# A change to a kernel

A Trainium2 kernel in raw Bass for eight cores. Each change is traced through the code before it is run; then its result is given, and at the end why.

## The inputs

From the reference program:

~~~python
kernel_name = 'mk_seq_postln_d1_jaxref_1024_54949a'
def setup_inputs(seed: int = 0):
    np.random.seed(seed)
    _w = jnp.asarray
    def _L0_attn_setup():
        import jax, jax.numpy as jnp
        import numpy as np
        DT = 1.0
        N_HEAD = 16
        key = jax.random.key(seed)
        ks = jax.random.split(key, 10)
        B, T, D = (2, 2048, 1024)
        s = 1.0 / np.sqrt(D)
        return {'x': jax.random.normal(ks[0], (B, T, D), dtype=jnp.float32), 'Wq': jax.random.uniform(ks[1], (D, D), jnp.float32, -s, s), 'bq': jnp.zeros((D,), jnp.float32), 'Wk': jax.random.uniform(ks[2], (D, D), jnp.float32, -s, s), 'bk': jnp.zeros((D,), jnp.float32), 'Wv': jax.random.uniform(ks[3], (D, D), jnp.float32, -s, s), 'bv': jnp.zeros((D,), jnp.float32), 'Wo': jax.random.uniform(ks[4], (D, D), jnp.float32, -s, s), 'bo': jnp.zeros((D,), jnp.float32), 'alpha': jnp.float32(0.01)}
    _L0_attn_in = _L0_attn_setup()
    def _L0_ffn_setup():
        import jax, jax.numpy as jnp
        import numpy as np
        BLOCK = 16
        _GRID = jnp.array([0.0, 0.5, 1.0, 1.5, 2.0, 3.0, 4.0, 6.0], dtype=jnp.float32)
        _MID = jnp.array([0.25, 0.75, 1.25, 1.75, 2.5, 3.5, 5.0], dtype=jnp.float32)
        def fp4_quant_dequant(x):
            shape = x.shape
            xb = x.reshape(shape[:-1] + (shape[-1] // BLOCK, BLOCK))
            scale = jnp.max(jnp.abs(xb), axis=-1, keepdims=True) / 6.0
            scale = jnp.maximum(scale, jnp.float32(1e-12))
            xn = xb / scale
            idx = jnp.searchsorted(_MID, jnp.abs(xn))
            q = _GRID[idx] * jnp.sign(xn) * scale
            return q.reshape(shape)
        def fp4_linear(x, w):
            xq = fp4_quant_dequant(x)
            wq = fp4_quant_dequant(w)
            return jnp.einsum('bsk,nk->bsn', xq, wq)
        key = jax.random.key(seed)
        k1, k2, k3, k4 = jax.random.split(key, 4)
        H, I = (1024, 2816)
        x = jax.random.normal(k1, (4, 4096, H), dtype=jnp.float32)
        w_gate = jax.random.normal(k2, (I, H), dtype=jnp.float32) * 0.02
        w_up = jax.random.normal(k3, (I, H), dtype=jnp.float32) * 0.02
        w_down = jax.random.normal(k4, (H, I), dtype=jnp.float32) * 0.02
        return {'x': x, 'w_gate': w_gate, 'w_up': w_up, 'w_down': w_down}
    _L0_ffn_in = _L0_ffn_setup()
    _d = {
        "L0_attn_x": _L0_attn_in["x"],
        "L0_attn_Wq": _L0_attn_in["Wq"],
        "L0_attn_bq": _L0_attn_in["bq"],
        "L0_attn_Wk": _L0_attn_in["Wk"],
        "L0_attn_bk": _L0_attn_in["bk"],
        "L0_attn_Wv": _L0_attn_in["Wv"],
        "L0_attn_bv": _L0_attn_in["bv"],
        "L0_attn_Wo": _L0_attn_in["Wo"],
        "L0_attn_bo": _L0_attn_in["bo"],
        "L0_attn_alpha": _L0_attn_in["alpha"],
        "L0_ffn_w_gate": _L0_ffn_in["w_gate"],
        "L0_ffn_w_up": _L0_ffn_in["w_up"],
        "L0_ffn_w_down": _L0_ffn_in["w_down"],
    }
    _x0 = _d["L0_attn_x"]
    _d["L0_attn_x"] = jax.random.normal(jax.random.fold_in(jax.random.key(seed), 1), (8, 2048, 1024), dtype=_x0.dtype)
    del _x0
    return _d
~~~

## The kernel

This version passes the check below. Parts that the changes do not touch are left out, as marked.

~~~python
import numpy as np
import concourse.bass as bass
import concourse.mybir as mybir
from concourse.bass_utils import run_bass_kernel_spmd
from contextlib import ExitStack
F32 = mybir.dt.float32
BF16 = mybir.dt.bfloat16
U16 = mybir.dt.uint16
AF = mybir.ActivationFunctionType
ALU = mybir.AluOpType
AX = mybir.AxisListType
T = 2048
D = 1024
NP = 8
NTT = T // 128
NCT = D // 128
QC = 512
NQC = T // QC
I_FF = 2816
HF = I_FF // 2
NIT = I_FF // 128
# ... lines 22 to 30 left out
class Tok:
    def __init__(self, sem, at, seq):
        self.sem = sem
        self.at = at
        self.seq = seq
        self.val = None
class Prog:
# ... lines 38 to 41 left out
        self.seq = 0
    def op(self, eng, at, fn, waits=(), sem=None, k=1, signal=True):
        self.seq += 1
        if sem is None and signal:
            sem = self.own[eng]
        tok = Tok(sem, at, self.seq) if sem is not None else None
        waits = [t for t in waits if t is not None]
        for t in waits:
            assert (t.at, t.seq) < (at, self.seq), (eng, t.at, at)
        self.ops[eng].append((at, self.seq, fn, waits, sem, k, tok))
        return tok
    def finish(self):
        for eng in self.ENGS:
            self.ops[eng].sort(key=lambda o: (o[0], o[1]))
            for (_, _, _, _, sem, k, tok) in self.ops[eng]:
                if sem is not None:
                    sem.n += k
                    tok.val = sem.n
    def emit(self, eng, e):
        done = {}
        for (_, _, fn, waits, sem, k, _) in self.ops[eng]:
            need = {}
            for t in waits:
                if t.val > need.get(t.sem, (0,))[0]:
                    need[t.sem] = (t.val, t.sem.h)
# ... lines 67 to 71 left out
            if sem is not None:
                i.then_inc(sem.h, k)
def build_program():
# ... lines 75 to 90 left out
    out_h = dram("out", [T, D], F32, "ExternalOutput")
    x1_d = dram("x1_scr", [T, D], F32, "Internal")
    x1q_d = dram("x1q_scr", [T, D], BF16, "Internal")
    hq_d = dram("hq_scr", [T, I_FF], BF16, "Internal")
    wgs_d = dram("wg_scr", [NIT, 128, D], BF16, "Internal")
    wus_d = dram("wu_scr", [NIT, 128, D], BF16, "Internal")
# ... lines 97 to 99 left out
    with es:
        for e, n in (("tensor", "sT"), ("vector", "sV"), ("scalar", "sA"), ("gpsimd", "sG")):
            p.own[e] = Sem(nc, es, n)
        sem = lambda n: Sem(nc, es, n)
        sems = lambda n, k: [Sem(nc, es, f"{n}{i}") for i in range(k)]
        BASE = 16384
        KB = 1024
        def sb(name, cols, dt, off):
            size = cols * (4 if dt == F32 else 2)
            assert off % 32 == 0 and BASE + off + size <= 229344, (name, off, size)
            return nc.alloc_sbuf_tensor_at(name, [128, cols], dt, offset=BASE + off).ap()
        O_C = 0
# ... lines 112 to 126 stand in the diff
        bvb = sb("bvb", D, F32, O_C + 5 * KB)
        tab = sb("tab", 1944, F32, O_C + 9 * KB)
        xT = sb("xTs", NCT * T, BF16, O_X).rearrange("p (q c t) -> p q c t", q=NQC, t=QC)
        attnT = sb("attnT", NP * T, BF16, O_AT).rearrange("p (c t) -> p c t", t=T)
# ... lines 131 to 149 stand in the diff
        qr = sb("qr", 88, F32, O_QZ + 22528)
        qs = sb("qs", 88, F32, O_QZ + 22880)
        ring = [sb(f"ring{i}", D, F32, O_X + 4 * KB * i) for i in range(4)]
        wo = sb("wos", NCT * D, BF16, O_X + 16 * KB).rearrange("p (c d) -> p c d", d=D)
        wdT = sb("wdT", NIT * D, BF16, O_X + 20 * KB).rearrange(
            "p (q i d) -> p q i d", i=NIT, d=128)
        wgT = sb("wgT", NIT * D, BF16, O_R1).rearrange("p (n c i) -> p n c i", c=NCT, i=128)
        wuT = sb("wuT", NIT * D, BF16, O_R1 + 44 * KB).rearrange(
            "p (n c i) -> p n c i", c=NCT, i=128)
        O_Z = O_R1 + 88 * KB
        hb = [sb(f"hb{i}", HF, F32, O_Z + 5632 * i) for i in range(3)]
        hq = [sb(f"hq{i}", HF, BF16, O_Z + 16896 + 2816 * i) for i in range(2)]
        hqT = [sb(f"hqT{i}", I_FF, BF16, O_Z + 22528 + 5632 * i).rearrange(
# ... lines 163 to 170 stand in the diff
        fr = sb("fr", 88, F32, O_C + 15 * KB)
# ... lines 172 to 179 stand in the diff
        TE, DV, AC, PO, SP = "tensor", "vector", "scalar", "gpsimd", "sync"
        op = p.op
        def quant_chain(src, xn, o, F, r, s):
            nb = F // 16
# ... lines 184 to 186 left out
            hi = xn.bitcast(U16)[:, 1::2]
            u = o.bitcast(U16)
            k = F / 1024.0
            return [
                (1.22 * k, lambda e: e.tensor_reduce(
                    out=r, in_=blk(src), axis=AX.X, op=ALU.max, apply_absolute_value=True)),
                (0.22, lambda e: e.tensor_scalar(
                    out=s, in0=r, scalar1=S_MUL, scalar2=S_MIN, op0=ALU.mult, op1=ALU.max)),
                (0.56 * k, lambda e: e.reciprocal(out=r, in_=s)),
                (1.23 * k, lambda e: e.scalar_tensor_tensor(
                    out=blk(xn), in0=blk(src), scalar=X_MUL, in1=bc(r),
                    op0=ALU.mult, op1=ALU.mult)),
                (0.69 * k, lambda e: e.tensor_scalar(
                    out=u, in0=hi, scalar1=32.0, scalar2=None, op0=ALU.add)),
# ... lines 201 to 206 left out
        d_x = sems("dX", 4)
        d_w = sems("dW", 2)
        d_v = sem("dWV")
        t_x, t_w, t_v = {}, {}, {}
        def load_x(c, a):
            t_x[c] = op(PO, a, lambda e: e.dma_start(
                out=xT[:, c], in_=xT_h[c].rearrange("p (c t) -> p c t", t=QC)),
                sem=d_x[c], k=16)
        def load_qk(hp, a, free):
            s = hp % 2
            for w, h in ((0, wq_h), (1, wk_h)):
                t_w[hp] = op(PO, a, lambda e, w=w, h=h: e.dma_start(
                    out=wqk[s][w], in_=h[hp].rearrange("p (c m) -> p c m", m=128)),
                    [free], sem=d_w[s], k=16)
        def load_v(g, a, free):
            t_v[g] = op(PO, a, lambda e: e.dma_start(
# ... lines 223 to 228 left out
        load_x(2, -100)
        load_x(3, -99)
        load_qk(1, -98, None)
        d_c = sem("dC")
# ... lines 233 to 240 stand in the diff
        for r0 in (0, 32):
            t_o = op(SP, -96, lambda e, r0=r0: e.dma_start(
                out=bof[r0:r0 + 1, :], in_=bo_h), [t_x[0]], sem=d_o, k=16)
        iota = lambda c0, pat, base, cm: op(
            PO, -97, lambda e: e.iota(out=tab[:, c0[0]:c0[1]], pattern=pat, base=base,
                                      channel_multiplier=cm,
                                      allow_small_or_imprecise_dtypes=True))
        iota((0, 896), [[1, 896]], -384, -1)
        iota((896, 1408), [[1, 512]], 0, 0)
        iota((1408, 1920), [[-1, 512]], 511, 0)
# ... lines 251 to 257 stand in the diff
        t1 = op(DV, -95.5, lambda e: e.tensor_scalar(
            out=aneg, in0=aneg, scalar1=-1.0, scalar2=None, op0=ALU.mult), [t_c])
        t2 = op(DV, -95.5, lambda e: e.scalar_tensor_tensor(
            out=tab, in0=tab, scalar=-1.0, in1=tab, op0=ALU.mult, op1=ALU.max), [t_i])
        t3 = op(AC, -95, lambda e: e.activation(
            out=tab, in_=tab, func=AF.Exp, scale=aneg[:, 0:1]), [t1, t2])
        t_tab = op(DV, -94, lambda e: e.tensor_scalar(
            out=tab[:, 896:1920], in0=tab[:, 896:1920], scalar1=0.125, scalar2=None,
            op0=ALU.mult), [t3])
        toep = tab[:, 0:896]
        strB = tab[:, 896:1408]
# ... lines 269 to 281 stand in the diff
        W0 = 2.6
        def at(u, j):
            x = 16 * u + j
            if x < 0:
                return x
            return x * W0 if x < 16 else 16 * W0 + (x - 16)
# ... lines 288 to 316 stand in the diff
        pfree = [([], -1e9), ([], -1e9)]
# ... lines 318 to 323 stand in the diff
        av_last = {}
        sd_exp = [None, None]
        sd_n = [0]
        sd_list, exp_put = [], set()
        def put_proj(job, keys):
            kind, a_, b_ = job
# ... lines 330 to 332 left out
            pt = sc_ps[2][:, bank * 512:(bank + 1) * 512]
            if kind == "V":
                g, tt = a_, b_
                need = [t_x[tt // 4], t_v[g]]
            else:
                hp, c = a_, b_
                need = [t_x[c], t_w[hp]]
            tok = None
            kk = fa + 0.02
            for i in range(NCT):
                kk = max(kk, keys[i])
                if kind == "V":
                    fn = lambda e, i=i: e.matmul(
                        out=pt, lhsT=xT[:, tt // 4, i, (tt % 4) * 128:(tt % 4 + 1) * 128],
                        rhs=wvs[:, i, :], start=(i == 0), stop=(i == NCT - 1))
                else:
                    w = wqk[hp % 2][0 if kind == "Q" else 1]
                    fn = lambda e, i=i, w=w: e.matmul(
                        out=pt, lhsT=w[:, i, :], rhs=xT[:, c, i, :],
                        start=(i == 0), stop=(i == NCT - 1))
                last = i == NCT - 1
                tok = op(TE, kk, fn, ft + need if i == 0 else [], signal=last)
# ... lines 355 to 385 stand in the diff
            proj_last["all"] = tok
            if kind == "Q" and c == 3 and hp + 2 < NP:
# ... lines 388 to 427 stand in the diff
                f = op(DV, km, lambda e: e.tensor_tensor(
# ... lines 429 to 435 stand in the diff
                s_tok[(u, j)] = (f, SD[n], n, km, None)
            else:
                s_tok[(u, j)] = (tok, pt, None, k0, buf)
                free_at[buf] = 1e9
        pt_n = [0]
        pt_free = [None] * PTR
        evac = {}
        norm = {}
        ex_last = [-50.0]
        av_at = [-50.0]
        def put_exp(u, j):
            hp, qc = units[u]
            kt = tiles[u][j]
            exp_put.add((u, j))
            tok, src, n, a0, buf = s_tok[(u, j)]
            k0 = max(ex_last[0] + 0.02, at(u, j) + 1.0, a0 + 0.05)
            ri = pt_n[0] % PTR
            pt_n[0] += 1
            if pt_free[ri] is not None:
                k0 = max(k0, pt_free[ri].at + 0.02)
            ex_last[0] = k0
            if n is not None:
                scl = 1.0
            elif kt < 4 * qc:
                m = 4 * qc - kt
                scl = sclB[:, m - 1:m]
            else:
                m = kt - 4 * qc - 4
                scl = sclA[:, m:m + 1]
            f = op(AC, k0, lambda e: e.activation(
                out=PT[ri], in_=src, func=AF.Exp, scale=scl), [tok, pt_free[ri], t_tab])
            if n is not None:
                sd_exp[n] = f
            else:
# ... lines 470 to 508 stand in the diff
        xi = 0
        def drain(cond):
            nonlocal xi
# ... lines 512 to 549 stand in the diff
        wg_r = wg_h.rearrange("(n q) c -> n q c", q=128)
        wu_r = wu_h.rearrange("(n q) c -> n q c", q=128)
        wd_r = wd_h.rearrange("(n q) i -> n q i", q=128)
        chunks = []
        for n in range(NIT):
            chunks.append((wg_r[n], wgs_d[n], D))
            chunks.append((wu_r[n], wus_d[n], D))
        for n in range(8):
            for h in range(2):
                chunks.append((wd_r[n, :, h * HF:(h + 1) * HF],
                               wds_d[n, :, h * HF:(h + 1) * HF], HF))
        d_wl = sems("dWL", 2)
        d_wt = sems("dWT", 2)
        d_ws = sems("dWS", 2)
# ... lines 564 to 570 stand in the diff
            f *= room
            for x, y in spans:
                if f <= y - x:
                    return x + f
                f -= y - x
            return spans[-1][1]
# ... lines 577 to 581 left out
        def w_load(k, a):
            src, _, F = chunks[k]
            loads[k] = op(SP, a, lambda e: e.dma_start(out=wst[k % 2][:, 0:F], in_=src),
                          [w_read.get(k - 2), t_x[2] if k < 2 else None],
                          sem=d_wl[k % 2], k=16)
        w_load(0, at(0, 3))
        w_load(1, at(0, 3.1))
        prev = None
        for k, (src, dst, F) in enumerate(chunks):
# ... lines 591 to 593 left out
            for n, (dur, fn) in enumerate(quant_chain(x, x, o, F, qr, qs)):
                need = [prev]
# ... lines 596 to 607 left out
            w_tr[k] = op(SP, cur + 0.1, lambda e, t3=t3, o=o: e.dma_start_transpose(
                out=t3, in_=o), [prev, w_st.get(k - 2)], sem=d_wt[s], k=16)
            w_st[k] = op(SP, cur + 5.0, lambda e, dst=dst, s=s, F=F: e.dma_start(
                out=dst, in_=wtr[s][:, 0:F]), [w_tr[k]], sem=d_ws[s], k=16)
# ... lines 612 to 617 left out
        gate = t_attn + [prev] + t_ws + [av_last[NP - 1]] + list(free_tok[0]) + list(free_tok[1])
        started = set()
        def fop(eng, a, fn, waits=(), sem=None, k=1, signal=True):
            waits = list(waits)
            if eng not in started:
                started.add(eng)
                waits += gate
# ... lines 625 to 631 stand in the diff
        d_wu = sems("dWU", 6)
        t_wg, t_wu = {}, {}
        wgs_r = wgs_d.rearrange("n p x -> p n x")
# ... lines 635 to 647 stand in the diff
        x_r = x_h.rearrange("(t p) d -> t p d", p=128)
        x1_r = x1_d.rearrange("(t p) d -> t p d", p=128)
        out_r = out_h.rearrange("(t p) d -> t p d", p=128)
        dve = [X0]
        queue = []
        fchain = [prev]
        class Chain:
            def __init__(self, ready, ops, done):
                self.ready = ready
                self.ops = ops
                self.toks = []
                self.done = done
                self.end = None
            def step(self):
                dur, fn, extra = self.ops[len(self.toks)]
                a = max(dve[0], self.ready)
                tk = fop(DV, a, fn, [self.toks[-1] if self.toks else fchain[0]] + extra())
                fchain[0] = tk
                self.toks.append(tk)
# ... lines 667 to 678 left out
        def urgent(t, dur, fn, waits):
            fill(t)
            a = max([t, dve[0]] + [w.at + 0.001 for w in waits if w is not None])
            tk = fop(DV, a, fn, waits)
# ... lines 683 to 689 left out
        def layer_norm(x, t, tk):
            st = 8 * (ln_n[0] % 8)
            ln_n[0] += 1
            c = lambda i: stat[:, st + i:st + i + 1]
            a1 = fop(AC, t, lambda e: e.activation(
                out=junk, in_=x, func=AF.Identity, accum_out=c(0)), [tk, junk_tok[0]])
            a2 = fop(AC, t + 0.01, lambda e: e.activation(
# ... lines 697 to 699 left out
            ts = lambda o, i, m, b_: (lambda e: e.tensor_scalar(
                out=c(o), in0=c(i), scalar1=m, scalar2=b_, op0=ALU.mult, op1=ALU.add))
            tt = lambda o, i, j, f: (lambda e: e.tensor_tensor(
                out=c(o), in0=c(i), in1=j, op=f))
            g1 = fop(PO, t, ts(2, 0, -1.0 / D, 0.0), [a2])
            g2 = fop(PO, t, ts(3, 1, 1.0 / D, EPS), [g1])
            g3 = fop(PO, t, tt(4, 2, c(2), ALU.mult), [g2])
            g4 = fop(PO, t, tt(5, 3, c(4), ALU.subtract), [g3])
            g5 = fop(PO, t, tt(6, 5, nhalf, ALU.pow), [g4])
            g6 = fop(PO, t, tt(7, 2, c(6), ALU.mult), [g5])
            n = fop(AC, t + 2.4, lambda e: e.activation(
                out=x, in_=x, func=AF.Identity, scale=c(6), bias=c(7)), [g6])
            return n, t + 3.7
# ... lines 713 to 734 stand in the diff
            ya = ps_y[y]
            need = [t_wo, y_free[y][0], norm[NU - 4 + tt // 4], t_bo]
            for c in range(2):
                fop(TE, t0, lambda e, c=c: e.matmul(
                    out=ya[:, c * 512:(c + 1) * 512], lhsT=one33[0:33, :],
                    rhs=bo33[0:33, c * 512:(c + 1) * 512], start=True, stop=False),
                    need if c == 0 else [], signal=False)
            for i in range(NCT):
                for c in range(2):
                    last = i == NCT - 1 and c == 1
                    tk = fop(TE, t0, lambda e, i=i, c=c: e.matmul(
                        out=ya[:, c * 512:(c + 1) * 512],
                        lhsT=attnT[:, i, tt * 128:(tt + 1) * 128],
                        rhs=wo[:, i, c * 512:(c + 1) * 512],
                        start=False, stop=(i == NCT - 1)), [], signal=last)
            pe[0] = t0 + 18 * SLOT
            w_last[0] = tk
            rt, t = urgent(pe[0] + 0.05, 1.25, lambda e: e.tensor_tensor(
                out=row, in0=ya, in1=row, op=ALU.add), [tk, ld])
            y_free[y] = (rt, t)
            nt, t = layer_norm(row, t + 0.05, rt)
            sv = fop(PO, t + 0.1, lambda e: e.dma_start(out=x1_r[tt], in_=row),
                     [nt], sem=d_ws2[s], k=16)
            x1_st[tt] = (sv, t + 3.5)
            w_free[s] = sv
        ring_n = [0]
        ring_user = [None, None, None]
        def take_ring():
            s = ring_n[0] % 3
# ... lines 764 to 770 stand in the diff
            return s, old
        x1_chain = {}
        x1q_tr = {}
        xt_last = {}
        xt_at = {}
        def start_x1(tt, t):
            s, fr_ = take_ring()
            row = ring[1 + s]
            sv, ts = x1_st[tt]
            a = max(t, ts - 2.0, fr_.at + 0.01, sv.at + 0.01)
            ld = fop(SP, a, lambda e: e.dma_start(out=row, in_=x1_r[tt]),
                     [fr_, sv], sem=d_rl[s], k=16)
# ... lines 783 to 785 left out
            def done_(tok, t_):
                b_ = max([t_ + 0.05] + ([xt_last[tt - 2].at + 0.01] if tt >= 2 else []))
                x1q_tr[tt] = fop(SP, b_, lambda e: e.dma_start_transpose(
                    out=x1qT[q], in_=x1q[q]), [tok, xt_last.get(tt - 2)],
# ... lines 790 to 805 left out
        d_last = {}
        def segment(tt, ci, xt):
            n0, nn = SEG[ci]
# ... lines 809 to 811 left out
            F = nn * 128
            half = ci // 3
# ... lines 814 to 818 left out
            hs = (h_n[0] - 1) % 3
            t0 = pe[0]
            for k_, (wT, pst, tw) in enumerate(((wgT, ps_g, t_wg), (wuT, ps_u, t_wu))):
                for i in range(NCT):
                    need = []
                    if i == 0:
                        need = [xt, tw[ci], silu_tok.get(n_ - 2) if k_ == 0
                                else mul_tok.get(n_ - 2)]
                        t0 = max([t0] + [w.at + 0.001 for w in need if w is not None])
                    last = i == NCT - 1
                    tk = fop(TE, t0, lambda e, i=i, wT=wT, pst=pst: e.matmul(
                        out=pst[g][:, 0:F], lhsT=x1qT[tt % 2][:, i, :],
                        rhs=wT[:, n0:n0 + nn, i, :], start=(i == 0),
                        stop=(i == NCT - 1)), need, signal=last)
# ... lines 833 to 836 left out
            mo = mul_tok.get(n_ - 2)
            si = fop(AC, max(t0 - 8 * SLOT * F / 512 + 0.05, mo.at + 0.01 if mo else 0),
                     lambda e: e.activation(
# ... lines 840 to 846 stand in the diff
            mul_tok[n_] = mu
            if ci % 3 == 2:
# ... lines 849 to 855 stand in the diff
                        [tok, fr_], sem=d_ht[half][tt % 2], k=16)
                    hq_at[idx] = b_ + 8.0
                cc = quant_chain(hb[hs], hb[hs], hq[q], HF, fr, fs)
                ex = [lambda: [mu], lambda: [], lambda: [], lambda: [],
                      lambda: [hq_tr.get(idx - 2)], lambda: [], lambda: []]
                c = Chain(t, [(d, f, x) for (d, f), x in zip(cc, ex)], done_)
                queue.append(c)
                h_chain[hs] = c
# ... lines 864 to 875 left out
        def job_d(tt):
            force(hcs[2 * tt + 1], 7)
            pe[0] = max(pe[0], hq_at[2 * tt + 1])
            s, fr_ = take_ring()
            row = ring[1 + s]
            a = max(pe[0] - 6.0, fr_.at + 0.01)
            ld = fop(SP, a, lambda e: e.dma_start(out=row, in_=x1_r[tt]),
                     [fr_, x1_st[tt][0]], sem=d_rl[s], k=16)
# ... lines 884 to 887 left out
            for it in range(NIT):
                for c in range(2):
                    last = it == NIT - 1 and c == 1
                    tk = fop(TE, t0, lambda e, it=it, c=c: e.matmul(
# ... lines 892 to 895 left out
                        if it == 0 and c == 0 else [], signal=last)
            pe[0] = t0 + 44 * SLOT
            d_last[tt] = tk
            rt, t = urgent(pe[0] + 0.05, 1.25, lambda e: e.tensor_tensor(
                out=row, in0=ya, in1=row, op=ALU.add), [tk, ld])
            y_free[y] = (rt, t)
            nt, t = layer_norm(row, t + 0.05, rt)
            sv = fop(PO, t + 0.1, lambda e: e.dma_start(out=out_r[tt], in_=row),
# ... lines 904 to 916 stand in the diff
            if tt == 6:
                start_x1(1, pe[0])
        wd_s = wds_d.rearrange("q p x -> p q x")
        for h in range(2):
            t_wd.append(fop(SP, pe[0] + 0.2, lambda e, h=h: e.dma_start(
# ... lines 922 to 924 left out
        for tt in range(NTT + LAG):
            if tt < NTT:
                job_g(tt)
                if tt + 2 < NTT:
# ... lines 929 to 932 left out
        for r in sorted(out_last):
            op(SP, END, lambda e, r=r: e.wait_ge(d_rs[r].h, d_rs[r].n), [], signal=False)
        p.finish()
        with nc.Block() as block:
            @block.tensor
            def _(e):
                p.emit("tensor", e)
            @block.vector
            def _(e):
                p.emit("vector", e)
            @block.scalar
            def _(e):
                p.emit("scalar", e)
            @block.gpsimd
            def _(e):
                p.emit("gpsimd", e)
            @block.sync
            def _(e):
# ... lines 951 to 981 left out
~~~

## The check

Each version is built for the chip and then run in the instruction-level simulator with its race detector on. The run must end, and the outputs must be finite and agree with the reference within bounds. A version can fail by a data race, a semaphore race, a deadlock, NaN or inf, wrong values, a read of memory that it has not written, or a refusal by the build. The simulator fills memory that was never written with NaN and refuses most reads of bytes that still belong to an earlier tile.

## Change 1, to the kernel above

~~~diff
--- before.py
+++ after.py
@@ -112,15 +112,14 @@
         O_X = 17 * KB
         O_AT = O_X + 32 * KB
         O_R1 = O_AT + 32 * KB
-        O_R2 = O_R1 + 46 * KB
-        O_EV = O_R2 + 48 * KB
-        O_QZ = O_EV + 6 * KB
+        O_R2 = O_R1 + 44 * KB
+        O_EV = O_R2 + 55 * KB
+        O_QZ = O_EV + 4 * KB
         bqs = sb("bqs", NCT, F32, O_C)
         bq8 = sb("bq8", NCT, F32, O_C + 32)
         bks = sb("bks", NCT, F32, O_C + 64)
         aneg = sb("aneg", 1, F32, O_C + 96)
         nhalf = sb("nhalf", 1, F32, O_C + 128)
-        ones64 = sb("ones64", 64, BF16, O_C + 256)
         stat = sb("stat", 64, F32, O_C + 384)
         one33 = sb("one33", 128, BF16, O_C + 640)
         bo33 = sb("bo33", D, BF16, O_C + 1 * KB)
@@ -131,19 +130,17 @@
         wqk = [[sb(f"wqk{s}{w}", NCT * 128, BF16, O_R1 + (2 * s + w) * 2 * KB)
                 .rearrange("p (c m) -> p c m", m=128) for w in range(2)] for s in range(2)]
         wvs = sb("wvs", NCT * 512, BF16, O_R1 + 8 * KB).rearrange("p (c m) -> p c m", m=512)
-        VV = [sb("V0", NTT * 512, BF16, O_R1 + 16 * KB).rearrange("p (k d) -> p k d", d=512),
-              sb("V1", NTT * 512, BF16, O_R2).rearrange("p (k d) -> p k d", d=512)]
-        KT, Q0, QB, QA = [], [], [], []
-        for s, o in ((0, O_R1 + 32 * KB), (1, O_R2 + 16 * KB)):
-            KT.append(sb(f"KT{s}", T, BF16, o))
-            Q0.append(sb(f"Qd{s}", T, BF16, o + 4 * KB))
-            QB.append(sb(f"Qb{s}", 3 * QC, BF16, o + 8 * KB))
-            QA.append(sb(f"Qa{s}", 3 * QC, BF16, o + 11 * KB))
+        VW = NTT * 4 * 192
+        Vt = [sb("V0", VW, BF16, O_R1 + 16 * KB), sb("V1", VW, BF16, O_R2)]
+        VV = [v.rearrange("p (k n d) -> p k n d", n=4, d=192) for v in Vt]
+        KT = [sb("KT0", T, BF16, O_R1 + 40 * KB), sb("KT1", T, BF16, O_R2 + 24 * KB)]
+        QR = [[sb(f"Q{i}{n}", QC, BF16, O_R2 + (28 + 3 * i + n) * KB) for n in range(3)]
+              for i in range(3)]
         PTR = 5
-        PT = [sb(f"PT{i}", 2 * QC, BF16, O_R2 + (30 + 2 * i) * KB) for i in range(PTR)]
-        SD = [sb(f"SD{i}", 2 * QC, F32, O_R2 + (40 + 4 * i) * KB) for i in range(2)]
-        AVs = [sb(f"AVs{i}", QC, F32, O_EV + 2 * KB * i) for i in range(2)]
-        recD = sb("recD", QC, F32, O_EV + 4 * KB)
+        PT = [sb(f"PT{i}", 2 * QC, BF16, O_R2 + (37 + 2 * i) * KB) for i in range(PTR)]
+        SD = [sb(f"SD{i}", 2 * QC, F32, O_R2 + (47 + 4 * i) * KB) for i in range(2)]
+        AVs = [sb("AVs0", QC, F32, O_EV), sb("AVs1", QC, F32, O_C + 3 * KB)]
+        recD = sb("recD", QC, F32, O_EV + 2 * KB)
         wst = [sb(f"wst{i}", HF, F32, O_QZ + 5632 * i) for i in range(2)]
         wqo = [sb(f"wqo{i}", HF, BF16, O_QZ + 11264 + 2816 * i) for i in range(2)]
         wtr = [sb(f"wtr{i}", HF, BF16, O_QZ + 16896 + 2816 * i) for i in range(2)]
@@ -163,8 +160,9 @@
             "p (i t) -> p i t", t=128) for i in range(2)]
         x1qT = [sb(f"x1qT{i}", D, BF16, O_Z + 33792 + 2 * KB * i).rearrange(
             "p (c t) -> p c t", t=128) for i in range(2)]
-        wrow = [ring[0], hb[0][:, 0:D], hb[1][:, 0:D], hb[2][:, 0:D],
-                sb("wrow4", D, F32, O_Z + 22528), sb("wrow5", D, F32, O_Z + 28160)]
+        wrow = [hb[0][:, 0:D], hb[1][:, 0:D], hb[2][:, 0:D],
+                sb("wrow4", D, F32, O_Z + 22528), sb("wrow5", D, F32, O_Z + 28160)] + ring
+        W_SLOT = [5, 6, 7, 8] + [(0, 1, 2, 3, 4, 5)[k % 6] for k in range(NTT - 4)]
         sg = [sb(f"sg{i}", QC, F32, O_C + 5 * KB + 2 * KB * i) for i in range(2)]
         x1q = [sb(f"x1q{i}", D, BF16, O_C + 9 * KB + 2 * KB * i) for i in range(2)]
         junk = sb("junk", D, BF16, O_C + 13 * KB)
@@ -172,8 +170,7 @@
         fs = sb("fs", 88, F32, O_C + 15 * KB + 384)
         ps = es.enter_context(nc.psum_tensor("ps", [128, 4096], F32)).ap()
         sc_ps = [ps[:, 1024 * i:1024 * (i + 1)] for i in range(3)]
-        ps_av = ps[:, 3072:3584]
-        ps_d = ps[:, 3584:4096]
+        ps_ab = [ps[:, 3072:3584], ps[:, 3584:4096]]
         ps_y = [ps[:, 0:1024], ps[:, 1024:2048]]
         ps_g = [ps[:, 2048:2560], ps[:, 2560:3072]]
         ps_u = [ps[:, 3072:3584], ps[:, 3584:4096]]
@@ -233,8 +230,8 @@
         for dst, src in ((bqs, bq_h), (bks, bk_h), (aneg, al_h)):
             t_c = op(SP, -100, lambda e, dst=dst, src=src: e.dma_start(out=dst, in_=src),
                      sem=d_c, k=16)
-        bof = sb("bof", D, F32, O_R2 + 16 * KB)
-        boh = sb("boh", D, F32, O_R2 + 20 * KB)
+        bof = sb("bof", D, F32, O_R2 + 47 * KB)
+        boh = sb("boh", D, F32, O_R2 + 51 * KB)
         d_b = sem("dB")
         t_b = op(SP, -96, lambda e: e.dma_start(out=bvb, in_=bv_h), [t_x[0]], sem=d_b, k=16)
         d_o = sem("dO")
@@ -251,7 +248,9 @@
         iota((1920, 1932), [[128, 12]], 128, -1)
         op(PO, -97, lambda e: e.memset(nhalf, -0.5))
         t_i = iota((1932, 1944), [[128, 12]], 1, 1)
-        op(DV, -95.5, lambda e: e.memset(ones64, 1.0))
+        for v in VV:
+            for k in range(NTT):
+                t_one = op(DV, -95.5, lambda e, v=v, k=k: e.memset(v[:, k, :, 64:128], 1.0))
         op(DV, -95.5, lambda e: e.memset(one33, 1.0))
         op(DV, -95.5, lambda e: e.tensor_scalar(
             out=bq8, in0=bqs, scalar1=0.125, scalar2=None, op0=ALU.mult), [t_c])
@@ -269,13 +268,13 @@
         strA = tab[:, 1408:1920]
         sclB = tab[:, 1920:1932]
         sclA = tab[:, 1932:1944]
-        b0 = op(DV, 1.0, lambda e: e.memset(bo33[0:64, :], 0.0))
-        b1 = op(DV, 1.01, lambda e: e.tensor_copy(out=bo33[0:1, :], in_=bof[0:1, :]),
+        b0 = op(DV, -94.0, lambda e: e.memset(bo33[0:64, :], 0.0))
+        b1 = op(DV, -93.8, lambda e: e.tensor_copy(out=bo33[0:1, :], in_=bof[0:1, :]),
                 [b0, t_o])
-        b2 = op(DV, 1.02, lambda e: e.tensor_copy(out=bo33[32:33, :], in_=bof[32:33, :]),
+        b2 = op(DV, -93.7, lambda e: e.tensor_copy(out=bo33[32:33, :], in_=bof[32:33, :]),
                 [b1])
-        b3 = op(DV, 1.03, lambda e: e.tensor_copy(out=boh[32:33, :], in_=bo33[32:33, :]), [b2])
-        t_bo = op(DV, 1.04, lambda e: e.tensor_tensor(
+        b3 = op(DV, -93.6, lambda e: e.tensor_copy(out=boh[32:33, :], in_=bo33[32:33, :]), [b2])
+        t_bo = op(DV, -93.5, lambda e: e.tensor_tensor(
             out=bo33[32:33, :], in0=bof[32:33, :], in1=boh[32:33, :], op=ALU.subtract), [b3])
         units = [(hp, qc) for hp in range(NP) for qc in range(NQC)]
         NU = len(units)
@@ -288,29 +287,24 @@
         tiles = {}
         for u, (hp, qc) in enumerate(units):
             di = [4 * qc + i for i in range(4)]
-            tiles[u] = di + [k for k in range(NTT) if k not in di]
-        def hp_jobs(hp):
-            return [("Q", hp, 0), ("K", hp, 0), ("K", hp, 1), ("K", hp, 2), ("K", hp, 3),
-                    ("Q", hp, 1), ("Q", hp, 2), ("Q", hp, 3)]
-        V0 = lambda t: ("V", 0, t)
+            nd = [k for k in range(NTT) if k not in di]
+            tiles[u] = [k for i in range(4) for k in nd[3 * i:3 * i + 3] + [di[i]]]
+        V0 = [("V", 0, t) for t in tiles[0]]
         jobs = {u: [] for u in range(NU)}
-        jobs[0] = [("K", 0, 1), V0(0), V0(1), V0(2), V0(3), ("K", 0, 2), V0(4), V0(5), V0(6),
-                   V0(7), ("K", 0, 3), V0(8), V0(9), ("Q", 0, 1), V0(10), V0(11), V0(12),
-                   V0(13), V0(14), V0(15)]
-        j1 = hp_jobs(1)
-        jobs[1] = [("Q", 0, 2)] + j1[0:2]
-        jobs[2] = [("Q", 0, 3)] + j1[2:5]
-        jobs[3] = j1[5:8]
+        jobs[0] = ([("K", 0, 1)] + V0[0:3] + [("K", 0, 2)] + V0[3:8] + [("K", 0, 3)] + V0[8:11]
+                   + [("Q", 0, 1)] + V0[11:16])
+        jobs[1] = [("Q", 0, 2), ("Q", 0, 3), ("K", 1, 0)]
+        jobs[2] = [("Q", 1, 0), ("K", 1, 1)]
+        jobs[3] = [("Q", 1, 1), ("K", 1, 2), ("K", 1, 3)]
         vj = [("V", 1, t) for t in range(NTT)]
-        for hp in range(2, 8):
-            jj = hp_jobs(hp)
-            for i in range(4):
-                u = 4 * (hp - 1) + i
-                jobs[u] = jj[2 * i:2 * i + 2]
-                if u < 16:
-                    n = 2 if u % 3 == 0 else 1
-                    jobs[u] = jobs[u] + vj[:n]
-                    vj = vj[n:]
+        for u in range(4, NU - 2):
+            jobs[u] = [("Q", (u + 2) // 4, (u + 2) % 4)]
+            if u // 4 + 1 < NP:
+                jobs[u].append(("K", u // 4 + 1, u % 4))
+            if u < 16:
+                n = 2 if u % 3 == 0 else 1
+                jobs[u] += vj[:n]
+                vj = vj[n:]
         assert not vj
         free_tok = [[], [], []]
         free_at = [-1e9, -1e9, -1e9]
@@ -318,6 +312,7 @@
         pbank = [0]
         last_at = [-90.0]
         q_tok, k_tok, v_tok = {}, {}, {}
+        q_last = {}
         proj_last = {}
         s_tok = {}
         slot_last = {}
@@ -355,73 +350,68 @@
             ke = kk + 0.1
             if kind == "V":
                 f = op(DV, ke, lambda e: e.tensor_tensor(
-                    out=VV[g][:, tt, :], in0=pt, in1=bvb[:, g * 512:(g + 1) * 512],
+                    out=VV[g][:, tt].rearrange("p n (h d) -> p n h d", d=64)[:, :, 0::2, :],
+                    in0=pt.rearrange("p (n h d) -> p n h d", n=4, h=2),
+                    in1=bvb[:, g * 512:(g + 1) * 512].rearrange("p (n h d) -> p n h d", n=4, h=2),
                     op=ALU.add), [tok, t_b])
                 v_tok[(g, tt)] = f
             elif kind == "K":
                 f = op(DV, ke, lambda e: e.tensor_scalar(
                     out=KT[hp % 2][:, c * 512:(c + 1) * 512], in0=pt,
                     scalar1=bks[:, hp:hp + 1], scalar2=None, op0=ALU.add),
-                    [tok, t_c, slot_last.get(hp - 2), t_bo if hp == 1 else None])
+                    [tok, t_c, slot_last.get(hp - 2)])
                 k_tok[(hp, c)] = f
             else:
                 ke += 0.6
+                qs_ = QR[(4 * hp + c) % 3]
+                old = q_last.get(4 * hp + c - 3)
                 f = op(AC, ke, lambda e: e.activation(
-                    out=Q0[hp % 2][:, c * 512:(c + 1) * 512], in_=pt, func=AF.Identity,
-                    bias=bq8[:, hp:hp + 1], scale=0.125),
-                    [tok, t_tab, slot_last.get(hp - 2), t_bo if hp == 1 else None])
-                q_tok[(hp, c, "d")] = f
-                for nm, ok, dst, st, cc in (("b", c > 0, QB, strB, c - 1),
-                                            ("a", c < 3, QA, strA, c)):
+                    out=qs_[0], in_=pt, func=AF.Identity,
+                    bias=bq8[:, hp:hp + 1], scale=0.125), [tok, t_tab, old])
+                q_tok[(hp, c, 0)] = f
+                for n, ok, st in ((1, c > 0, strB), (2, c < 3, strA)):
                     if ok:
                         ke += 0.05
-                        f = op(DV, ke, lambda e, dst=dst, st=st, cc=cc: e.scalar_tensor_tensor(
-                            out=dst[hp % 2][:, cc * 512:(cc + 1) * 512], in0=pt,
-                            scalar=bqs[:, hp:hp + 1], in1=st, op0=ALU.add, op1=ALU.mult),
-                            [f, slot_last.get(hp - 2)])
-                        q_tok[(hp, c, nm)] = f
+                        f = op(DV, ke, lambda e, n=n, st=st: e.scalar_tensor_tensor(
+                            out=qs_[n], in0=pt, scalar=bqs[:, hp:hp + 1], in1=st,
+                            op0=ALU.add, op1=ALU.mult), [f, old])
+                        q_tok[(hp, c, n)] = f
             pfree[bank] = ([f], ke)
             free_tok[2] = pfree[0][0] + pfree[1][0]
             free_at[2] = max(pfree[0][1], pfree[1][1])
             proj_last["all"] = tok
             if kind == "Q" and c == 3 and hp + 2 < NP:
                 load_qk(hp + 2, ke + 0.1, tok)
-            if kind == "V" and g == 0 and tt == NTT - 1:
+            if kind == "V" and g == 0 and tt == tiles[0][NTT - 1]:
                 load_v(1, ke + 0.1, tok)
-        def put_score(u, j):
+        def put_score(u, j, nominal):
             hp, qc = units[u]
             kt = tiles[u][j]
-            diag = j < 4
-            buf = (2, 0, 1, 2)[j] if diag else j % 2
-            nominal = at(u, j) - 1.0
-            if j == 0 and u > 0:
-                nominal = at(u, -2) - 1.15
-            k0 = max(last_at[0] + 0.02, nominal, free_at[buf] + 0.02)
-            last_at[0] = k0
+            diag = j % 4 == 3
+            buf = 2 if diag else (j - j // 4) % 2
+            k0 = max(last_at[0] + 0.01, nominal, free_at[buf] + 0.02)
             sl = hp % 2
-            if diag:
-                Qs, q0, nm = Q0[sl], qc * 512, "d"
-            elif kt < 4 * qc:
-                Qs, q0, nm = QB[sl], (qc - 1) * 512, "b"
-            else:
-                Qs, q0, nm = QA[sl], qc * 512, "a"
-            need = free_tok[buf] + [q_tok[(hp, qc, nm)], k_tok[(hp, kt // 4)]]
+            n = 0 if diag else (1 if kt < 4 * qc else 2)
+            Qs = QR[u % 3][n]
+            need = free_tok[buf] + [q_tok[(hp, qc, n)], k_tok[(hp, kt // 4)]]
             k0 = max([k0] + [t.at + 0.02 for t in need])
-            last_at[0] = k0
+            if not diag:
+                last_at[0] = k0
             pt = sc_ps[buf]
             for half in range(2):
                 r0 = 64 * half
                 tok = op(TE, k0, lambda e, r0=r0, half=half: e.matmul(
                     out=pt[:, half * 512:(half + 1) * 512],
                     lhsT=KT[sl][r0:r0 + 64, kt * 128:(kt + 1) * 128],
-                    rhs=Qs[r0:r0 + 64, q0:q0 + 512], start=True, stop=True,
+                    rhs=Qs[r0:r0 + 64, :], start=True, stop=True,
                     tile_position=(r0, 0)), need if half == 0 else [], signal=half == 1)
             slot_last[hp] = tok
+            q_last[u] = tok
             if diag:
                 n = sd_n[0] % 2
                 sd_n[0] += 1
                 sd_list.append((u, j))
-                x0 = 384 - 128 * j
+                x0 = 384 - 128 * (j // 4)
                 km = k0 + 0.1
                 if sd_exp[n] is not None:
                     km = max(km, sd_exp[n].at + 0.02)
@@ -429,7 +419,7 @@
                     out=SD[n].rearrange("p (h q) -> p h q", h=2),
                     in0=pt.rearrange("p (h q) -> p h q", h=2),
                     in1=toep[:, x0:x0 + 512].unsqueeze(1).broadcast_to([128, 2, 512]),
-                    op=ALU.mult), [tok, t_tab, sd_exp[n]])
+                    op=ALU.mult), [tok, t_tab, sd_exp[n], t_bo if u == 0 else None])
                 free_tok[buf], free_at[buf] = [f], km
                 if buf == 2:
                     pfree[0] = pfree[1] = ([f], km)
@@ -470,39 +460,42 @@
                 free_tok[buf], free_at[buf] = [f], k0
             g = hp // 4
             first, last = j == 0, j == NTT - 1
-            need = [f, v_tok[(g, kt)]]
-            if first:
-                need += evac.get(u - 1, [])
-            ka = max([k0 + 0.6, av_at[0] + 0.02] + [t.at + 0.02 for t in need])
+            need = [f, v_tok[(g, kt)], t_one if u == 0 and first else None]
+            ka = max([k0 + (1.2 if first else 0.6), av_at[0] + 0.02]
+                     + [t.at + 0.02 for t in need if t is not None])
+            for half in range(2):
+                if first and u > 0:
+                    need = need + evac[u - 1][half]
+                    ka = max([ka] + [t.at + 0.02 for t in evac[u - 1][half]])
+                tok = op(TE, ka, lambda e, half=half: e.matmul(
+                    out=ps_ab[half], lhsT=VV[g][:, kt, hp % 4, 64 * half:64 * half + 128],
+                    rhs=PT[ri][:, half * 512:(half + 1) * 512], start=first, stop=last),
+                    need, signal=half == 1 or last)
+                need = []
+                if last:
+                    av_half[half] = tok
             av_at[0] = ka
-            for half in range(2):
-                r0 = 64 * half
-                d0 = (hp % 4) * 128 + half * 64
-                op(TE, ka, lambda e, half=half, r0=r0, d0=d0: e.matmul(
-                    out=ps_av[r0:r0 + 64, :], lhsT=VV[g][:, kt, d0:d0 + 64],
-                    rhs=PT[ri][:, half * 512:(half + 1) * 512], start=first, stop=last,
-                    skip_group_check=True, tile_position=(0, r0)),
-                    need if half == 0 else [], signal=False)
-            for half in range(2):
-                r0 = 64 * half
-                tok = op(TE, ka, lambda e, half=half, r0=r0: e.matmul(
-                    out=ps_d[r0:r0 + 64, :], lhsT=ones64,
-                    rhs=PT[ri][:, half * 512:(half + 1) * 512], start=first, stop=last,
-                    skip_group_check=True, tile_position=(0, r0)), [], signal=half == 1)
             pt_free[ri] = tok
             av_last[hp] = tok
             if last:
                 s = u % 2
-                cp = op(DV, ka + 0.1, lambda e: e.tensor_copy(out=AVs[s], in_=ps_av),
-                        [tok, norm.get(u - 2)])
-                ln = op(AC, ka + 0.9, lambda e: e.activation(
-                    out=recD, in_=ps_d, func=AF.Ln), [tok, norm.get(u - 1)])
+                ev = []
+                for half in range(2):
+                    lo, hi = slice(64 * half, 64 * half + 64), slice(64 - 64 * half, 128 - 64 * half)
+                    cp = op(DV, ka + 0.1 + 0.01 * half, lambda e, half=half, lo=lo: e.tensor_copy(
+                        out=AVs[s][lo, :], in_=ps_ab[half][lo, :]),
+                        [av_half[half], norm.get(u - 2)])
+                    ln = op(AC, ka + 0.9 + 0.01 * half, lambda e, half=half, lo=lo, hi=hi:
+                            e.activation(out=recD[lo, :], in_=ps_ab[half][hi, :], func=AF.Ln),
+                            [av_half[half], norm.get(u - 1)])
+                    ev.append([cp, ln])
                 rc = op(AC, ka + 1.9, lambda e: e.activation(
                     out=recD, in_=recD, func=AF.Exp, scale=-1.0), [ln])
-                evac[u] = [cp, ln]
+                evac[u] = ev
                 norm[u] = op(PO, ka + 2.0, lambda e: e.tensor_tensor(
                     out=attnT[:, hp, qc * QC:(qc + 1) * QC], in0=AVs[s], in1=recD,
                     op=ALU.mult), [cp, rc])
+        av_half = [None, None]
         put_proj(("Q", 0, 0), [-9.0] * 8)
         put_proj(("K", 0, 0), [-8.0] * 8)
         exps = [(u, j) for u in range(NU) for j in range(NTT)]
@@ -512,38 +505,36 @@
             while cond():
                 put_exp(*exps[xi])
                 xi += 1
-        seq = [("S", 0, 0)]
+        seq = []
         for u in range(NU):
+            sc = W0 if u == 0 else 1.0
+            for j in range(NTT):
+                if j % 4 == 3:
+                    a_ = at(u, j - 3) - 0.5 * sc
+                else:
+                    a_ = at(u, j) - 0.98
+                seq.append((a_, "S", u, j))
             n = len(jobs[u])
-            if u == 0:
-                spots = [(int(i * 16 / n), [at(0, i * 16 / n) - 0.7 + 0.01 * m
-                                            for m in range(8)]) for i in range(n)]
-            else:
-                where = [3 + (i * 10) // (8 * n) for i in range(8 * n)]
-                spots = [(where[8 * i], [at(u, w) - 0.7 for w in where[8 * i:8 * i + 8]])
-                         for i in range(n)]
-            pj = list(zip(spots, jobs[u]))
-            for j in range(1, NTT):
-                while pj and pj[0][0][0] < j:
-                    (_, keys), job = pj.pop(0)
-                    seq.append(("P", job, keys))
-                if j == 14 and u > 0 and u + 1 < NU:
-                    seq.append(("S", u + 1, 0))
-                seq.append(("S", u, j))
-            for (_, keys), job in pj:
-                seq.append(("P", job, keys))
-            if u == 0:
-                seq.append(("S", 1, 0))
-        for kind, a_, b_ in seq:
+            for i, job in enumerate(jobs[u]):
+                if u == 0:
+                    a_ = at(0, i * 16 / n) - 1.5
+                    keys = [a_ + 0.01 * m for m in range(8)]
+                else:
+                    b_ = at(u, 4 * (i * 4 // n) + 1) + 0.3
+                    keys = [b_, b_, b_ + 1, b_ + 1, b_ + 1, b_ + 2, b_ + 2, b_ + 2]
+                seq.append((keys[0], "P", job, keys))
+        seq.sort(key=lambda t: t[0])
+        for nominal, kind, a_, b_ in seq:
             if kind == "P":
                 put_proj(a_, b_)
+                continue
+            j = b_
+            if j % 4 == 3:
+                if sd_n[0] >= 2:
+                    drain(lambda: sd_list[sd_n[0] - 2] not in exp_put)
             else:
-                j = b_
-                buf = (2, 0, 1, 2)[j] if j < 4 else j % 2
-                drain(lambda: free_at[buf] > 1e8)
-                if j < 4 and sd_n[0] >= 2:
-                    drain(lambda: sd_list[sd_n[0] - 2] not in exp_put)
-                put_score(a_, j)
+                drain(lambda: free_at[(j - j // 4) % 2] > 1e8)
+            put_score(a_, j, nominal)
         drain(lambda: xi < len(exps))
         A_END = ex_last[0] + 4.0
         t_attn = [norm[u] for u in range(NU - 4, NU)]
@@ -564,7 +555,7 @@
         total = sum(sum(d for d, _ in quant_chain(wst[0][:, 0:F], wst[0][:, 0:F],
                                                   wqo[0][:, 0:F], F, qr, qs))
                     for _, _, F in chunks)
-        spans = [(at(0, 5), at(0, 15.5))] + [(at(u, 2.4), at(u, 15.9)) for u in range(1, NU)]
+        spans = [(at(0, 5), at(0, 16))] + [(at(u, 1.9), at(u, 16.4)) for u in range(1, NU)]
         spans[-1] = (spans[-1][0], at(NU - 1, 6))
         room = sum(y - x for x, y in spans)
         def place(f):
@@ -625,7 +616,7 @@
             return op(eng, a, fn, waits, sem=sem, k=k, signal=signal)
         d_wo = sem("dWO")
         t_pj = proj_last["all"]
-        t_wo = op(PO, at(28, 4), lambda e: e.dma_start(
+        t_wo = op(PO, at(30, 1), lambda e: e.dma_start(
             out=wo, in_=wo_h.rearrange("p (c d) -> p c d", d=D)), [t_pj], sem=d_wo, k=16)
         SEG = [(0, 4), (4, 4), (8, 3), (11, 4), (15, 4), (19, 3)]
         d_wg = sems("dWG", 6)
@@ -635,13 +626,13 @@
         wus_r = wus_d.rearrange("n p x -> p n x")
         flat = lambda a: a.rearrange("p n c i -> p n (c i)")
         for c, (n0, nn) in enumerate(SEG):
-            t_wg[c] = op(SP, at(28, 8) + c, lambda e, n0=n0, nn=nn: e.dma_start(
+            t_wg[c] = op(SP, at(30, 1) + c, lambda e, n0=n0, nn=nn: e.dma_start(
                 out=flat(wgT[:, n0:n0 + nn]), in_=wgs_r[:, n0:n0 + nn, :]),
                 [t_pj, slot_last[6], av_last[3]] + t_wgu, sem=d_wg[c], k=16)
         d_rl = sems("dRL", 4)
         d_rs = sems("dRS", 4)
-        d_wl2 = sems("dYL", 6)
-        d_ws2 = sems("dYS", 6)
+        d_wl2 = sems("dYL", 9)
+        d_ws2 = sems("dYS", 9)
         d_xt = sems("dXT", 2)
         d_ht = [sems("dHTa", 2), sems("dHTb", 2)]
         d_wdl = sems("dWDL", 2)
@@ -713,22 +704,21 @@
         y_free = [(None, 0.0), (None, 0.0)]
         y_n = [0]
         pe = [X0]
-        w_free = {i: None for i in range(6)}
-        w_alias = {i: [] for i in range(6)}
+        w_free = {i: None for i in range(9)}
         x1_st = {}
         w_last = [None]
         def job_w(tt):
-            s = tt % 6
+            s = W_SLOT[tt]
             row = wrow[s]
-            if s == 0 and tt < 6:
-                a = at(29, 0)
+            if tt < 4:
+                a = at(30, 1)
                 ld = op(SP, a, lambda e: e.dma_start(out=row, in_=x_r[tt]),
                         [t_pj], sem=d_wl2[s], k=16)
             else:
                 a = max(X0 - 8.0, pe[0] - 12.0,
                         w_free[s].at + 0.01 if w_free[s] else 0.0)
                 ld = fop(SP, a, lambda e: e.dma_start(out=row, in_=x_r[tt]),
-                         [w_free[s]] if tt >= 6 else gate, sem=d_wl2[s], k=16)
+                         [w_free[s]] if w_free[s] else gate, sem=d_wl2[s], k=16)
             y = y_n[0] % 2
             y_n[0] += 1
             t0 = max(pe[0], y_free[y][1] + 0.01, a + 0.1)
@@ -764,7 +754,7 @@
             ring_n[0] += 1
             old = ring_user[s]
             if old is None:
-                return s, t_pj
+                return s, w_free[6 + s]
             if isinstance(old, Chain):
                 force(old, 5)
                 return s, old.toks[4]
@@ -840,7 +830,7 @@
                 out=sg[g][:, 0:F], in_=ps_g[g][:, 0:F], func=AF.Silu), [tg, mo])
             silu_tok[n_] = si
             ch_ = h_chain[hs]
-            old = ch_.toks[4] if ch_ is not None else w_free[1 + hs]
+            old = ch_.toks[4] if ch_ is not None else w_free[hs]
             mu, t = urgent(t0 + 0.05, 0.68 * F / 512, lambda e: e.tensor_tensor(
                 out=hb[hs][:, c0:c0 + F], in0=sg[g][:, 0:F], in1=ps_u[g][:, 0:F],
                 op=ALU.mult), [tk, si, old])
@@ -849,7 +839,7 @@
                 idx = 2 * tt + half
                 q = idx % 2
                 def done_(tok, t_):
-                    fr_ = d_last.get(tt - 2, w_free[4 + tt % 2] if tt < 2 else None)
+                    fr_ = d_last.get(tt - 2, w_free[3 + tt % 2] if tt < 2 else None)
                     b_ = max(t_ + 0.05, fr_.at + 0.01)
                     hq_tr[idx] = fop(SP, b_, lambda e: e.dma_start_transpose(
                         out=hqT[tt % 2][:, 11 * half:11 * half + 11, :], in_=hq[q]),
@@ -904,13 +894,13 @@
                      [nt], sem=d_rs[s], k=16)
             ring_user[s] = sv
             out_last[s] = sv
-        job_w(0)
-        started.add(SP)
+        for tt in range(4):
+            job_w(tt)
         for c, (n0, nn) in enumerate(SEG):
             t_wu[c] = op(SP, X0 - 7.0 + 0.1 * c, lambda e, n0=n0, nn=nn: e.dma_start(
                 out=flat(wuT[:, n0:n0 + nn]), in_=wus_r[:, n0:n0 + nn, :]),
                 gate, sem=d_wu[c], k=16)
-        for tt in range(1, NTT):
+        for tt in range(4, NTT):
             job_w(tt)
             if tt == 4:
                 start_x1(0, pe[0])
~~~

### Trace

1. The hunks, in order.
- Layout: O_R2 = O_R1+44 KB, R2 is 55 KB, EV is 4 KB; `ones64` is gone.
- V tiles become 192 wide per head pair, Q becomes a ring of three, PT/SD/AVs/recD move.
- `wrow` has nine slots and `W_SLOT` is new.
- PSUM `ps_av`/`ps_d` become `ps_ab[0..1]`, banks 6 and 7.
- `bof`/`boh` move; V gets ones memsets; the `bo33` ops run early.
- Tile order, jobs and `q_last` change, as do the projection evacuations.
- `put_score` takes a nominal time; AV and evacuation are rewritten; `seq` is sorted.
- `spans`, the `wo`/`wg` load times, the nine-slot `job_w`, and the aliases in `take_ring`/`segment`/`done_` change.
- The start order of the last phase changes.

2. Space. O_X=17K, O_AT=49K, O_R1=81K, O_R2=125K, O_EV=180K, O_QZ=184K. The end is 188416+22880+352 = 211648; plus BASE 16384 = 228032, against 229344. It fits by 1312 bytes. V is 16·4·192·2 = 24576 B: V0 is R1+16..40K, KT0 40..44K. In R2: V1 0..24, KT1 24..28, Q 28..37, PT 37..47, SD 47..55. AVs0 and recD fill EV. AVs1 is at O_C+3..5K, between `bo33` (1..3K) and `bvb` (5K); the listing shows nothing else there. No two live tiles overlap.

3. Does `bof`/`boh` at R2+47/51K collide with SD? It is exactly SD0 and SD1. The first SD writes wait on `t_bo if u == 0`, and later ones follow on the same engine. `bof` is loaded under `t_o` (both DMAs, 32 on dO), which `b1` waits for. The removed `t_bo` waits on K/Q are no longer needed, since KT1 and Q do not overlap the new place.

4. Ones and V layout. Each pair is [A | ones | B]. `memset(v[:, k, :, 64:128])` writes the middle; the V evacuation writes h = 0 and 2 of three 64-wide blocks. Input 512 = 4·2·64, output 4·2·64. The pattern has three free dims, and only `pt` is in PSUM. lhsT for half 0 is columns 0:128 (A, ones); for half 1 it is 64:192 (ones, B). So bank 6 has A in rows 0..63 and sums in 64..127; bank 7 has sums in 0..63 and B in 64..127. The first AV waits on `t_one`; V1 uses wait on `v_tok`, a later Vector completion.

5. Evacuation. half 0: lo=0..63, hi=64..127; half 1: lo=64..127, hi=0..63. These match step 4. `AVs` and `recD` are both fully written. `rc` waits only on the second `ln`; the first precedes it in ScalarE's FIFO and on the same counted semaphore. `norm` waits on the second `cp` and on `rc`. Are Vector and Scalar in one bank together a conflict? `cp` reads [lo], `ln` reads [hi]: different 32-partition quadrants, which the Trainium skill's PSUM page says run clean. TensorE's half 1 writes bank 7 while half 0's bank 6 is read.

6. Reuse of `ps_ab`: half h of unit u's first matmul adds `evac[u - 1][half]`, both readers. Half 0 of the last tile signals (`half == 1 or last`), so `av_half[0]` is a real token. `av_half` is bound before the first call. AVs waits on `norm(u-2)`, recD on `norm(u-1)`.

7. Tile order for unit 0: [4,5,6,0, 7,8,9,1, 10,11,12,2, 13,14,15,3]. Is K present before each score? K(0,1) is traced at -1.5; diagonal j=3 at -1.3 uses kt 0; S(0,0) at -0.98 uses kt 4. K(0,2) is job 4 at 6.82, and its first user j=5 is at 12.02. K(0,3) is at 19.3, user j=10 at 25.02. V: draining at S(0,2), 4.22, needs V0[0], traced 0.58. S(0,6), 14.62, drains j=3,4; V jobs at 8.9 and 10.98. S(0,14), 35.4, drains j=12, V at 31.78. V0[15] comes at 38.02, before unit 1's scores. No missing token.

8. Buffers: j - j//4 gives 0,1,2 | 3,4,5, so buf alternates 0,1,0,1,0,1 for non-diagonals and each reuse drains its exp. x0 = 384-128·(j//4) matches kt = 4qc + j//4.

9. Q ring. Jobs: Q(0,2), Q(0,3) in u=1; Q(1,0) in u=2; Q(1,1) in u=3; then Q for u+2 up to u=29, which gives Q(7,3). Slot (u+2)%3 belonged to unit u-1, guarded by `q_last`. Is the last traced score also the last executed? Diagonals do not advance `last_at`, so this is the risky point. j=15 is traced at 11.5, j=14 at 13.02. A Q job keyed 9.3..11.3 would free bank pair 2 near 12.1, so the diagonal goes at 12.12, still before 13.02. SD reuse needs exp of j=7, at about 8. In unit 0, j=15 lands near 29.9 against 35.4. `q_last` and `slot_last` both cover the diagonal.

10. K: K(hp+1) quarters over u=4hp..4hp+3, before unit 4hp+4; K(1,·) is complete by u=3. KT[hp%2] is guarded by `slot_last(hp-2)`. `load_qk(hp+2)` follows Q(hp,3) in u=4hp+1, after K(hp,3) in u=4hp-1. K(hp+2,0) comes at u=4hp+4, after the load. V1 jobs: u=4..15 with two at 6, 9, 12, 15 give 16. `load_v(1)` triggers on tile 3, the last V0 job.

11. Projection against diagonal in PSUM pair 2: keys run 1.3–3.3, 5.3–7.3, 9.3–11.3, 13.3–15.3; diagonals at 3.5, 7.5, 11.5, 15.5. Each waits the other's evacuation through `free_tok[2]`/`pfree`. Every wait names an earlier (`at`, `seq`) pair and queues sort by that pair, so no cycle forms.

12. Last phase. wgT is R1 0..44K: wqk, wvs, V0, KT0, guarded by `t_pj`, `av_last[3]`, `slot_last[6]`. It no longer touches R2. wuT and O_Z (R2+44K on) wait on `gate`. O_Z ends at 206K, exactly where `qr` starts. Removing `started.add(SP)` only adds the gate again to the first SP `fop`, which also names `gate`.

13. Early rows: W_SLOT 5..8 are ring0..3 over xT, after `t_pj`. tt=4..9 take 0..5: slots 0..4 use gate, slot 5 waits tt=0's store. tt=10..15 repeat. `take_ring` uses ring[1+s] and `w_free[6 + s]`: matches tt=1,2,3, set before tt=4 starts x1. hb uses slots 0..2, hqT slots 3+tt%2 (wrow4/wrow5 offsets O_Z+22528/28160): all match. Semaphore arrays are size nine. The definition of X0 is left out, but the margins to the last norm (ex_last+2.6) keep their form.

14. Weighing. No fault was found. The riskiest new accesses are the cross-half `Ln` read, which shares a bank with the Vector copy and is closed by the lo/hi slices, and Q-ring reuse, closed by `q_last.get(4 * hp + c - 3)` with j=14 after the diagonal. What remains is unseen lines around X0 and proj timing. The forecast is a pass.

Verdict before the run: it passes the check (chance of passing: 86 in 100).

### Result

The version passed the check. It also gave the right result on a Trainium2 chip.

## Why change 1 passed

A near version failed with a data race:

~~~text
RaceCondition: Single-core race (core 0)
READ(wvs_59) without proper synchronization with prior op WRITE(wvs_59) that updates dWV to 32, but this READ only waited on dWV >= 16. The prior op is SDMA packets on SWDGE queue 0 (qPoolDynamic) engines 0,1,2,3,4,5,6,7,8,9,10,11,12,13,14,15 (#9 on engine 0).
Prior Instruction I-11194 :  PL DMACopy out=[dt.bfloat16@wvs_59_set:[[4096, 128], [1, 4096]]] in=[dt.float32@wv_set+524288:[[4096, 128], [1, 4096]]] queue=qPoolDynamic mode=Copy oob_is_err=True cce_op=AluOpType.bypass single_packet=False ant_dge_precooked=False  update:S[dWV]+=16
[cut]
~~~

From that version to this one:

~~~diff
--- before.py
+++ after.py
@@ -383,5 +383,5 @@
             if kind == "Q" and c == 3 and hp + 2 < NP:
                 load_qk(hp + 2, ke + 0.1, tok)
-            if kind == "V" and g == 0 and tt == NTT - 1:
+            if kind == "V" and g == 0 and tt == tiles[0][NTT - 1]:
                 load_v(1, ke + 0.1, tok)
         def put_score(u, j, nominal):
~~~

The easiest place to break was the single buffer `wvs`. `load_v(1)` refills it, and must not do so while V group 0 still has projections to run. The new order gives `tiles[0]` = 4,5,6,0, 7,8,9,1, 10,11,12,2, 13,14,15,3, and `V0` follows it. Tile 15 is therefore the fifteenth V job and tile 3 the last. The trigger `tt == tiles[0][NTT - 1]` picks tile 3, so the load waits on the token of the last matmul that reads the old weights. That matmul completes after all earlier TensorE readers.

The near version kept `tt == NTT - 1` and fired on tile 15. The write then waited only for tile 15's matmuls. Tile 3's projection came later and, for `wvs`, waited only on `t_v[0]`, which is dWV >= 16. The message says this: the write from `wv_set+524288` (group 1; 128·4096 elements in) takes dWV to 32, and the read waited on dWV >= 16. The reader is likely a matmul of tile 3; the message does not name it.

The rule comes from the message and the code: a refill of a buffer whose readers are all on TensorE, as here, must be ordered after the last of them in issue order. Before the change `V0(15)` ended `jobs[0]`, so the old condition was right there.

The trace in hindsight. The forecast was right. Step 10 decided the real risk: "`load_v(1)` triggers on tile 3, the last V0 job", supported by the order in step 7. Step 14 did not rank it and named the `Ln` read and the Q ring as riskiest.

One step is false. Step 12 says of wgT "It no longer touches R2". It never did: wgT is 22·1024·2 = 45056 bytes, 44 KB, and O_R2 was at O_R1+46 KB before.

The result settles step 14's doubts about X0 and projection timing for this build, and the Q-ring reuse and cross-half `Ln`, also on the chip by its right result. Step 13 rested on the left-out definition of X0.

To carry over. When a change reorders the jobs that read a shared single buffer, check that the condition which triggers its refill still names the last reader in the new order, not the highest index.
